# A change to a kernel

A Trainium2 kernel in Tile. Each change is traced through the code before it is run; then its result is given, and at the end why.

## The inputs

The reference program's inputs, by name, type and shape:

~~~text
L0_attn_x: float32 [4, 512, 256]
L0_attn_norm1_w: float32 [256]
L0_attn_wq: float32 [256, 128]
L0_attn_wk: float32 [256, 128]
L0_attn_wv: float32 [256, 256]
L0_attn_w_ig: float32 [256, 8]
L0_attn_b_ig: float32 [8]
L0_attn_w_fg: float32 [256, 8]
L0_attn_b_fg: float32 [8]
L0_attn_w_og: float32 [256, 256]
L0_attn_mh_w: float32 [256]
L0_attn_w_out: float32 [256, 256]
L0_attn_norm2_w: float32 [256]
L0_attn_w_gate: float32 [256, 1024]
L0_attn_w_up: float32 [256, 1024]
L0_attn_w_down: float32 [1024, 256]
L0_ffn_Wg: float32 [704, 256]
L0_ffn_Wu: float32 [704, 256]
L0_ffn_Wd: float32 [256, 704]
L0_ffn_Wr: float32 [8, 256]
L0_ffn_Ag: float32 [8, 16, 256]
L0_ffn_Bg: float32 [8, 704, 16]
L0_ffn_Au: float32 [8, 16, 256]
L0_ffn_Bu: float32 [8, 704, 16]
L0_ffn_Ad: float32 [8, 16, 704]
L0_ffn_Bd: float32 [8, 256, 16]
L1_attn_weight_qkv: float32 [768, 256]
L1_attn_weight_out: float32 [256, 256]
L1_ffn_w_gate: float32 [256, 1024]
L1_ffn_w_up: float32 [256, 1024]
L1_ffn_w_down: float32 [1024, 256]
~~~

## The kernel

This version passes the check below. Parts that the changes do not touch are left out, as marked.

~~~python
from contextlib import ExitStack
import concourse.bass as bass
import concourse.tile as tile
from concourse import mybir
from concourse.masks import make_identity
from concourse._compat import with_exitstack
F32 = mybir.dt.float32
AF = mybir.ActivationFunctionType
ALU = mybir.AluOpType
AX = mybir.AxisListType
P = 128
B, S, D = 4, 512, 256
NJ = S // P
KD = D // P
H, DQK, DV = 8, 16, 32
FF, NF = 1024, 1024 // P
DFF = 704
FCH = [(c * P, min(P, DFF - c * P)) for c in range((DFF + P - 1) // P)]
NFC = len(FCH)
E, R, K_TOP = 8, 16, 2
CAP = 15.0
LORA_SCALE = 2.0
AH, ADH = 16, 16
LOWEST = -3.0e38
FAR = 3.0e4
@with_exitstack
def layers_kernel(ctx: ExitStack, tc: tile.TileContext, io: dict, out: bass.AP):
    nc = tc.nc
    x_d = io["x"]
    const = ctx.enter_context(tc.tile_pool(name="const", bufs=1))
    wts = ctx.enter_context(tc.tile_pool(name="wts", bufs=1))
    xres = ctx.enter_context(tc.tile_pool(name="xres", bufs=1))
    dram = ctx.enter_context(tc.tile_pool(name="dram", bufs=2, space=bass.MemoryType.DRAM))
    psum = ctx.enter_context(tc.tile_pool(name="psum", bufs=1, space=bass.MemoryType.PSUM))
    count = [0]
    def n_of(ap):
        n = 1
        for m in ap.shape[1:]:
            n *= m
        return n
    class Clock:
        SILU = (AF.Silu,)
        ANY = (AF.Square, AF.Copy, AF.Identity)
        def __init__(self):
            self.free = dict.fromkeys(("pe", "dve", "act", "pool", "sp", "dma"), 0.0)
            self.spans, self.before, self.rings = {}, {}, {}
            self.banks, self.held = [None] * 7, set()
            self.table = self.array = None
            self.stalls = []
        def ring(self, t, key, n):
            names = self.rings.setdefault(key, [])
            names.append(t[:].tensor.name)
            if len(names) > n:
                self.before[names[-1]] = names[-1 - n]
        def bank_free(self, i):
            name = self.banks[i]
            if name is None:
                return 0.0
            spans = self.spans.get(name)
            if name in self.held or not spans or spans[-1][4] == "pe":
                return 1e9
            return max(max(s[2], s[3]) for s in spans)
        def take_bank(self, t):
            i = min(range(7), key=self.bank_free)
            name = t[:].tensor.name
            if self.banks[i] is not None:
                self.before[name] = self.banks[i]
            self.banks[i] = name
        def room(self, n):
            return sorted(self.bank_free(i) for i in range(7))[n - 1]
        def part(self, ap):
            if ap.space == bass.MemoryType.DRAM:
                return 0, 1 << 40
            step = ap.ap[0][0]
            lo = ap.offset % step if step else ap.offset
            return lo, lo + 1 + sum(abs(st) * (n - 1) for st, n in ap.ap[1:])
        def known(self, name):
            if name not in self.spans:
                end = 0.0
                if name in self.before:
                    end = max((max(s[2], s[3]) for s in self.known(self.before[name])), default=0.0)
                self.spans[name] = [(0, 1 << 40, end, end, "")]
            return self.spans[name]
        def ready(self, *aps, reads=False, but=None):
            t = 0.0
            for ap in aps:
                lo, hi = self.part(ap)
                for s in self.known(ap.tensor.name):
                    if s[0] < hi and lo < s[1] and s[4] != but:
                        t = max(t, s[2], s[3] if reads else 0.0)
            return t
        def over(self, *aps):
            return self.ready(*aps, reads=True)
        def took(self, kind, op, out, ins, args, start):
            n = max([n_of(out), *(n_of(i) for i in ins)])
            if kind == "pool":
                if ALU.pow in args:
                    return 0.38 + 0.158 * n
                return 0.1 + n * (0.0022 if op == "tensor_tensor" else 0.001)
            scalars = [i for i in ins if n_of(i) == 1 and n > 1]
            if kind == "act":
                return 0.2 + 0.00083 * n + 0.08 * bool(scalars)
            if op == "tensor_tensor_scan":
                return 0.15 + 0.0025 * n
            if op == "reciprocal":
                return 0.15 + 0.0063 * n
            data = [i for i in ins if i not in scalars]
            here = all(str(i.space) == str(data[0].space) == "SB" for i in data) if data else False
            us = 0.15 + 0.00106 * n + 0.06 * bool(scalars)
            if here and op.startswith("tensor_scalar") or op == "tensor_copy" and here:
                us = 0.15 + 0.0006 * n
            elif here and len(data) > 1 and all(i.dtype == mybir.dt.bfloat16 for i in data):
                us = 0.15 + 0.00053 * n
            if here and (len(data) > 1 or op.startswith("tensor_scalar")) and n > 64:
                us += max(0.0, min(us, self.free["pool"] - start))
            return us
        def issue(self, kind, op, args, kw, us=None, what=None):
            operands = [*args, *kw.values()]
            aps = [o for o in operands if hasattr(o, "tensor") and hasattr(o, "offset")]
            out, ins = aps[0], aps[1:]
            if "out" in kw:
                out = kw["out"]
                ins = [i for i in aps if i is not out]
            start = max(self.free[kind], self.ready(out, reads=True, but=kind),
                        self.ready(*ins, but=kind))
# ... lines 126 to 145 left out
        def dma(self, out, in_, us):
            start = max(self.free["sp"], self.over(out), self.ready(in_))
            self.free["sp"] = start + 0.05
            self.free["dma"] = max(start, self.free["dma"]) + us
            end = self.free["dma"] + 2.0
            for ap, w, r in ((out, end, 0.0), (in_, 0.0, end)):
                self.known(ap.tensor.name).append((*self.part(ap), w, r, "dma"))
    clock = Clock()
    def new(pool, shape, tag, bufs=None, dtype=F32):
        count[0] += 1
        kw = {} if bufs is None else {"bufs": bufs}
        t = pool.tile(shape, dtype, tag=tag, name=f"{tag}_{count[0]}", **kw)
        clock.ring(t, (id(pool), tag), bufs or (2 if tag in ("xn", "xnT") else 1))
        return t
    def mm_ps(name):
        count[0] += 1
        t = psum.tile([P, 512], F32, tag="mm", bufs=7, name=f"{name}_{count[0]}")
        clock.take_bank(t)
        return t
    def acc_ps():
        return new(psum, [P, 512], "acc", 1)
    class InOrder:
        def __init__(self, engine, kind):
            self.engine, self.kind = engine, kind
        def __getattr__(self, name):
            f = getattr(self.engine, name)
            def run(*args, **kw):
                if self.kind != "pe":
                    clock.issue(self.kind, name, args, kw)
                return tc.keep_in_program_order(f(*args, **kw))
            return run
    pe, dve, act, pool = (InOrder(e, k) for e, k in (
        (nc.tensor, "pe"), (nc.vector, "dve"), (nc.scalar, "act"), (nc.gpsimd, "pool")))
    class Flow:
        def __init__(self):
            self.streams = []
        @property
        def now(self):
            return clock.free["pe"]
        def add(self, gen, wait=0.0):
            self.streams.append([self.now + wait, gen])
        def step(self, s):
            t = next(s[1], None)
            if t is None:
                self.streams.remove(s)
            else:
                s[0] = t
        def idle(self, t, why=""):
            if t > self.now:
                clock.stalls.append((self.now, t - self.now, "idle " + why))
                clock.free["pe"] = t
        def soon(self, us=0.5):
            return self.now + us
        def wait(self, *aps, banks=0, over=False):
            while True:
                t = clock.ready(*aps, reads=over)
                room = clock.room(banks) if banks else 0.0
                if room > 1e8:
                    room = self.soon()
                yield max(t, room)
                if not banks or clock.room(banks) <= self.now:
                    return
        def run(self, main):
            for t in main:
                while True:
                    s = min(self.streams, key=lambda s: s[0], default=None)
                    if s is not None and (s[0] <= self.now or t > self.now and s[0] < t):
                        self.idle(s[0], s[1].__name__)
                        self.step(s)
                    elif t > self.now:
                        self.idle(t, main.__name__)
                    else:
                        break
        def until(self, done):
            while not done():
                s = min(self.streams, key=lambda s: s[0])
                self.idle(s[0], s[1].__name__)
                self.step(s)
    flow = Flow()
    def mm(out, lhsT, rhs, start, stop, at_once=1, **kw):
        array = (lhsT.shape[0], n_of(lhsT))
        us = 2 * max(0.107, n_of(rhs) * 0.00084) / at_once + 0.1 * (array != clock.array)
        clock.array = array
        clock.issue("pe", "matmul", (out, lhsT, rhs), {}, us)
        pe.matmul(out, lhsT, rhs, start=start, stop=stop, **kw)
    def transpose(out, in_, eye):
        array = (in_.shape[0], n_of(in_))
        us = 0.11 + 0.1 * (array != clock.array)
        clock.array = array
        clock.issue("pe", "transpose", (out, in_, eye), {}, us)
        pe.transpose(out, in_, eye)
    def dma(out, in_, us):
        nc.sync.dma_start(out=out, in_=in_)
        clock.dma(out, in_, us)
    def load(t, src):
        dma(t, src, n_of(t) * t.shape[0] * 4 / 0.25e6)
        return t
    def weight(name, n, tag=None, width=None):
        d = io[name]
        kk = d.shape[0] // P
        t = new(wts, [P, width or kk * n], tag or name)[:, 0 : kk * n].rearrange(
            "p (k n) -> p k n", n=n)
        return load(t, d.rearrange("(k p) n -> p k n", p=P))
    def column(name):
        t = new(const, [P, KD], name)
        return load(t, io[name].rearrange("(k p) -> p k", p=P))
    x_sb = []
    def load_x(j):
        t = new(xres, [P, B, D], f"x{j}")
        x_sb.append(load(t, x_d[:, j * P : (j + 1) * P, :].rearrange("b p d -> p b d")))
# ... lines 256 to 267 left out
    agT = weight("AgT", E * R)
    auT = weight("AuT", E * R)
    load_x(1)
    w_og = weight("w_og", D)
    wguT = new(wts, [P, 2, KD, DFF], "wguT")
    for n, name in enumerate(("WgT", "WuT")):
        load(wguT[:, n, :, :], io[name].rearrange("(k p) n -> p k n", p=P))
    lora = new(wts, [P, 2 * DFF + (NFC + 1) * E * R], "lora")
# ... lines 276 to 282 left out
        for half in range(2):
# ... lines 284 to 289 left out
    w_out = weight("w_out", D)
    norm2_c = column("norm2_w")
    w_gate = weight("w_gate", FF)
    w_up = weight("w_up", FF)
    w_down = weight("w_down", D)
    for j in range(2, NJ):
        load_x(j)
    ident = new(const, [P, P], "ident")
    make_identity(nc, ident)
    ones = new(const, [B * H, P], "ones")
    nc.gpsimd.memset(ones, 1.0)
    mhalf = new(const, [P, B * H], "mhalf")
    nc.gpsimd.memset(mhalf, -0.5)
    parity = new(const, [P, 2], "parity")
    nc.vector.tensor_reduce(
        parity, ident.rearrange("p (a b c) -> p b a c", a=4, b=2, c=16), AX.XY, ALU.add
    )
    nc.vector.tensor_scalar_mul(parity, parity, DQK**-0.5)
    before = new(const, [P, E, E], "before")
    nc.gpsimd.memset(before, 1.0)
    nc.gpsimd.affine_select(
        out=before, in_=before, pattern=[[1, E], [-1, E]], compare_op=ALU.is_gt,
        fill=0.0, base=0, channel_multiplier=0,
    )
    late = new(const, [P, P], "late")
    nc.gpsimd.memset(late, 0.0)
    nc.gpsimd.affine_select(
        out=late, in_=late, pattern=[[1, P]], compare_op=ALU.is_ge, fill=FAR, base=0,
        channel_multiplier=-1)
    own_head = new(const, [P, H, DV + 1], "own_head")
    nc.gpsimd.memset(own_head, 1.0)
    for base, step in ((0, -DQK), (DQK - 1, DQK)):
        nc.gpsimd.affine_select(
            out=own_head, in_=own_head, pattern=[[step, H], [0, DV + 1]], compare_op=ALU.is_ge,
            fill=0.0, base=base, channel_multiplier=1 if step < 0 else -1)
    def inv_sqrt(o, i):
        n = i.shape[1]
        pool.tensor_tensor(out=o, in0=i, in1=mhalf[:, 0:n], op=ALU.pow)
    def layernorm(pool, x, xn):
        stats = new(pool, [P, NJ, 6], "stats", 2)
        mv = new(pool, [P, NJ, 2], "mv", 2)
        rstd = new(pool, [P, NJ], "rstd", 2)
        for j in range(NJ):
            dve.bn_stats(stats[:, j, :], x[:, j, :])
            dve.bn_aggr(mv[:, j, :], stats[:, j, :])
        dve.tensor_scalar(rstd, mv[:, :, 1], 1e-5, None, ALU.add)
        inv_sqrt(rstd, rstd)
        for j in range(NJ):
            dve.tensor_scalar(
                xn[:, j, :], x[:, j, :], mv[:, j, 0:1], rstd[:, j : j + 1], ALU.subtract, ALU.mult
            )
        return mv, rstd
    def transposed(src, dst, k, scale=None):
        pt = mm_ps("pt")
        for i in range(B):
            transpose(pt[:, i * P : (i + 1) * P], src(i, k), ident)
        if scale is None:
            act.copy(dst[:, k, :], pt)
        else:
            act.mul(dst[:, k, :], pt, scale[:, k : k + 1])
    def project(ps, w, xT, lo, n):
        for k in range(KD):
            mm(ps[0:n, :], w[:, k, lo : lo + n], xT[:, k, :], start=(k == 0), stop=(k == KD - 1))
    both = ctx.enter_context(tc.tile_pool(name="both", bufs=2))
    xTs = {}
    def front_rows(j):
        xn = new(both, [P, B, D], "xn")
        layernorm(both, x_sb[j], xn)
        xT = new(both, [P, KD, S], "xnT")
        for k in range(KD):
            yield from flow.wait(xn, banks=1)
            transposed(lambda l, k: xn[:, l, k * P : (k + 1) * P], xT, k)
        yield from flow.wait(xT)
        xTs[j] = xT
    with ExitStack() as l0:
        wk0 = l0.enter_context(tc.tile_pool(name="l0", bufs=1))
        sm = l0.enter_context(tc.tile_pool(name="l0s", bufs=1))
        HB = H * B
        W = H * (DV + 1)
        def tmp():
            return new(wk0, [P, 512], "tmp", 7)
        def cols_of(i):
            return slice(i * P, (i + 1) * P)
        def by_head(t):
            return t.rearrange("p (h d) -> p h d", h=H)
        carry = {}
        state = [new(wk0, [P, H, DV + 1], f"state{b}") for b in range(B)]
        xns, rrs, xnTs, h2Ts, routes = {}, {}, {}, {}, {}
        attended, routed, mixed, added, passed = set(), set(), set(), set(), {-1}
        def front(j):
            xn = new(both, [P, B, D], "xn")
            mv, rstd = layernorm(both, x_sb[j], xn)
            rr = new(sm, [P, B], "rr", 2)
            dve.tensor_tensor(rr, rstd, rstd, ALU.mult)
            dve.tensor_tensor(rr, rr, mv[:, :, 1], ALU.mult)
            dve.tensor_scalar(rr, rr, 1e-6, None, ALU.add)
            inv_sqrt(rr, rr)
            xnT = new(both, [P, KD, S], "xnT")
            for k in range(KD):
                yield from flow.wait(xn, banks=1)
                transposed(lambda i, k: xn[:, i, k * P : (k + 1) * P], xnT, k)
            xns[j], rrs[j], xnTs[j] = xn, rr, xnT
            yield from flow.wait(xnT, banks=1)
            lg = mm_ps("lg")
            for b in range(B):
                for k in range(KD):
                    mm(lg[:, b * E : (b + 1) * E], xnT[:, k, cols_of(b)], wrT[:, k, :],
                       start=(k == 0), stop=(k == KD - 1))
            yield from flow.wait(lg)
            pr = new(sm, [P, B, E], "pr")
            dve.tensor_copy(pr, lg[:, 0 : B * E].rearrange("p (b e) -> p b e", e=E))
            st = new(sm, [P, B], "pst")
            dve.tensor_reduce(st, pr, AX.X, ALU.max)
            dve.tensor_tensor(pr, pr, st.unsqueeze(2).to_broadcast([P, B, E]), ALU.subtract)
            act.activation(pr, pr, AF.Exp)
            yield from flow.wait(pr)
            dve.tensor_reduce(st, pr, AX.X, ALU.add)
            dve.reciprocal(st, st)
            dve.tensor_tensor(pr, pr, st.unsqueeze(2).to_broadcast([P, B, E]), ALU.mult)
            own = pr.unsqueeze(3).to_broadcast([P, B, E, E])
            other = pr.unsqueeze(2).to_broadcast([P, B, E, E])
            gt, eq = (tmp()[:, 0 : B * E * E].rearrange("p (b e f) -> p b e f", e=E, f=E)
                      for _ in range(2))
            dve.tensor_tensor(gt, other, own, ALU.is_gt)
            dve.tensor_tensor(eq, other, own, ALU.is_equal)
            dve.tensor_tensor(
                eq, eq, before.unsqueeze(1).to_broadcast([P, B, E, E]), ALU.mult)
            dve.tensor_tensor(gt, gt, eq, ALU.add)
            rank = new(sm, [P, B, E], "rank")
            dve.tensor_reduce(rank, gt, AX.X, ALU.add)
            routes[j] = pr, rank
            routed.add(j)
        def mlstm(j):
# ... lines 423 to 483 left out
            if not first:
                for b in range(B):
                    yield from flow.wait(qs, state[b], banks=1)
                    h_ps = mm_ps("h_ps")
                    mm(h_ps[:, 0:W], qs[:, cols_of(b)], state[b].rearrange("p h d -> p (h d)"),
# ... lines 489 to 516 left out
            for s in range(2):
                t = new(wk0, [P, H // 2, S], "ct", 2)
                dma(t, by_parity[s].partition_broadcast(P), 3.0)
                ct.append(t)
            yield from flow.wait(*([fm_row] if last else [fm_row, m_end]), banks=1)
            t_ps = mm_ps("t_ps")
            for n, row in enumerate((g_row, fm_row, m_row)):
# ... lines 524 to 545 left out
                dve.tensor_tensor(dec[:, sub_n, :, :], carry["all"], m_all, ALU.subtract)
# ... lines 547 to 549 left out
            def spread_dec(n, b):
                return dec[:, n, :, b : b + 1].to_broadcast([P, H, DV + 1])
# ... lines 552 to 557 left out
            def pass_on():
                k_tok = new(wk0, [P, B, P], "qs")
                yield from flow.wait(kT, banks=1)
                kt_ps = mm_ps("kt_ps")
                for b in range(B):
                    transpose(kt_ps[:, cols_of(b)], kT[:, cols_of(b)], ident)
                act.copy(k_tok, kt_ps.rearrange("p (b c) -> p b c", c=P))
                for b in range(B):
                    wv = new(wk0, [P, H, DV + 1], "wv", 2)
                    pool.tensor_tensor(
                        out=wv, in0=va[:, b, :, :], in1=spread_dec(new_n, b), op=ALU.mult)
                    if not first:
                        pool.tensor_tensor(
                            out=state[b], in0=state[b], in1=spread_dec(sub_n, b), op=ALU.mult)
                    yield from flow.wait(wv, k_tok, banks=1)
                    st_ps = mm_ps("st_ps")
                    mm(st_ps[:, 0:W], k_tok[:, b, :], wv.rearrange("p h d -> p (h d)"),
                       start=True, stop=True)
                    got = by_head(st_ps[:, 0:W])
                    if first:
                        dve.tensor_tensor(state[b], got, own_head, ALU.mult)
                    else:
                        own = new(wk0, [P, H, DV + 1], "wv", 2)
                        dve.tensor_tensor(own, got, own_head, ALU.mult)
                        pool.tensor_tensor(out=state[b], in0=state[b], in1=own, op=ALU.add)
                passed.add(j)
            if not last:
                flow.add(pass_on(), 1)
            def weighted(s, r0):
                hp = mm_ps("hp")
                for r in (r0, r0 + 1):
                    for b in range(B):
                        lo = ((r - r0) * B + b) * (DV + 1)
                        mm(hp[:, lo : lo + DV + 1], ct[s][:, r, cols_of(b)], va[:, b, 2 * r + s, :],
                           start=True, stop=True)
                for r in (r0, r0 + 1):
                    lo = (r - r0) * B * (DV + 1)
                    got = hp[:, lo : lo + B * (DV + 1)].rearrange("p (b d) -> p b d", b=B)
                    to = hr[:, :, 2 * r + s, :]
                    if first:
                        dve.tensor_copy(to, got)
                    else:
                        dve.tensor_tensor(to, got, to, ALU.add)
            for s in range(2):
                for r in range(H // 2):
                    yield from flow.wait(ct[s])
                    h = 2 * r + s
                    for b in range(B):
                        dve.scalar_tensor_tensor(
                            ct[s][:, r, cols_of(b)], ct[s][:, r, cols_of(b)],
                            g_col[:, h, b : b + 1], late, ALU.subtract, ALU.max)
                yield from flow.wait(ct[s])
                act.activation(ct[s], ct[s], AF.Exp, scale=-1.0)
            for s in range(2):
                yield from flow.wait(ct[s], banks=4)
                qks = [mm_ps("qk") for _ in range(H // 2)]
                for b in range(B):
                    for r, qk in enumerate(qks):
                        mm(qk[:, cols_of(b)], kT[32 * r : 32 * r + 32, cols_of(b)],
                           qm[32 * r : 32 * r + 32, s, cols_of(b)], start=True, stop=True,
                           at_once=4)
                for r, qk in enumerate(qks):
                    dve.tensor_tensor(ct[s][:, r, :], qk, ct[s][:, r, :], ALU.mult)
                for r in range(0, H // 2, 2):
                    yield from flow.wait(ct[s][:, r : r + 2, :], banks=1)
                    weighted(s, r)
            if first:
                for k in range(KD):
                    pool.tensor_scalar(
                        w_out[:, k, :], w_out[:, k, :], mh_c[:, k : k + 1], 0.5, ALU.mult,
                        ALU.mult)
            sg = new(wk0, [P, KD, S], "qm")
            for k in range(KD):
                yield from flow.wait(banks=1)
                o_ps = mm_ps("o_ps")
                project(o_ps, w_og, hinT, k * P, P)
                act.activation(sg[:, k, :], o_ps, AF.Tanh, scale=0.5)
            yield from flow.wait(hr)
            den = new(sm, [P, B, H], "den")
            dve.scalar_tensor_tensor(
                den, hr[:, :, :, DV], -1.0, hr[:, :, :, DV], ALU.mult, ALU.max)
            dve.tensor_tensor(den, den, em, ALU.max)
            dve.reciprocal(den, den)
            hn = new(wk0, [P, B, H, DV], "normed")
            hv = hr[:, :, :, 0:DV]
            act.activation(hn, hv, AF.Square)
            yield from flow.wait(hn)
# ... lines 645 to 696 left out
            h2Ts[j] = h2T
        def add_down(xb, bp, terms):
            yield from flow.wait(banks=1)
            yp = mm_ps("yp")
            for i in range(2):
                for n, (a, lo, w) in enumerate(terms):
                    if n % 4 == 0 and i == 0:
                        yield from flow.wait(*(t[0] for t in terms[n : n + 4]))
                    elif n % 4 == 0:
                        yield 0
                    mm(yp[:, i * D : (i + 1) * D], a[:, lo + i * P : lo + (i + 1) * P], w,
                       start=(n == 0), stop=(n == len(terms) - 1))
            xv = xb[:, bp : bp + 2, :].rearrange("p b d -> p (b d)")
            dve.tensor_tensor(xv, yp, xv, ALU.add)
        def mlp(j):
            h2T, xb = h2Ts[j], x_sb[j]
            aT = []
            for f in range(NF):
                yield from flow.wait(h2T, banks=1)
                gp = mm_ps("gp")
                project(gp, w_gate, h2T, f * P, P)
                sl = tmp()
                act.activation(sl, gp, AF.Silu)
                yield from flow.wait(banks=1)
                up = mm_ps("up")
                project(up, w_up, h2T, f * P, P)
                aT.append(new(wk0, [P, S], "hid", 10))
                dve.tensor_tensor(aT[f], up, sl, ALU.mult)
            def down():
                for bp in range(0, B, 2):
                    yield from add_down(
                        xb, bp, [(aT[f], bp * P, w_down[:, f, :]) for f in range(NF)])
                added.add(j)
            flow.add(down())
        def experts(j):
            T = S // 2
            xnT, xb = xnTs[j], x_sb[j]
            pr, rank = routes[j]
            def spread(src):
                t = tmp().rearrange("p (b e r) -> p b e r", e=E, r=R)
                pool.tensor_copy(t, src.unsqueeze(3).to_broadcast([P, B, E, R]))
                yield from flow.wait(t, banks=1)
                ps = mm_ps("spread")
                for b in range(B):
                    transpose(
                        ps[:, cols_of(b)], t[:, b, :, :].rearrange("p e r -> p (e r)"), ident)
                return ps
            low = []
            for n, w in enumerate((agT, auT)):
                yield from flow.wait(xnT, banks=1)
                lp = mm_ps("lp")
                project(lp, w, xnT, 0, P)
                t = tmp()
                act.mul(t, lp, LORA_SCALE)
                low.append(t)
            rank_ps = yield from spread(rank)
            rankT = new(wk0, [P, S], "rankT")
            act.copy(rankT, rank_ps)
            for n in range(2):
                own = new(wk0, [P, K_TOP, S], f"low{n}")
                for s in range(K_TOP):
                    dve.scalar_tensor_tensor(
                        own[:, s, :], rankT, float(s), low[n], ALU.is_equal, ALU.mult)
                pool.tensor_tensor(
                    out=own[:, 1, :], in0=own[:, 1, :], in1=own[:, 0, :], op=ALU.subtract)
                low[n] = own
            def slots(t):
                return t.rearrange("p (s n) -> p s n", s=K_TOP)
            def here(half):
                return slice(half * T, (half + 1) * T)
            last = NFC - 1
            pair = [(half * (P // 2), half, last) for half in range(2)]
            order = [pair] + [[(0, half, c)] for half in range(2) for c in range(last)]
            def products(ps, parts, step):
                for m in range(2):
                    for k in range(KD if step == 0 else 1):
                        for r0, half, c in parts:
                            f0, n = FCH[c]
                            o = ps[r0 : r0 + n, m * T : (m + 1) * T]
                            if step == 0:
                                mm(o, wguT[:, m, k, f0 : f0 + n], xnT[:, k, here(half)],
                                   start=(m == k == 0), stop=False, at_once=len(parts),
                                   skip_group_check=True)
                            else:
                                mm(o, (bgT, buT)[m][:, f0 : f0 + n],
                                   low[m][:, step - 1, here(half)], start=False,
                                   stop=(step == 2 and m == 1), at_once=len(parts),
                                   skip_group_check=True)
            def gated(ps, to):
                sl = new(wk0, [P, T], "sl", 3)
                act.activation(sl, ps[:, 0:T], AF.Silu)
                dve.tensor_tensor(to, ps[:, T:], sl, ALU.mult)
            rooms, hb, he, dps = {}, {}, {}, {}
            ended = set()
            def finish(half):
                t = tmp()
                for s in range(K_TOP):
                    dve.scalar_tensor_tensor(
                        slots(t)[:, s, :], rankT[:, here(half)], float(s), wT[:, here(half)],
                        ALU.is_equal, ALU.mult)
                yield from flow.wait(dps[half])
                dve.tensor_tensor(t, dps[half], t, ALU.mult)
                dw = new(wk0, [P, T], "dw", 1)
                dve.tensor_tensor(dw, slots(t)[:, 0, :], slots(t)[:, 1, :], ALU.add)
                ended.add(half)
                terms = [(hb[half, c], 0, wdT[:, c, :]) for c in range(last)]
                yield from add_down(
                    xb, 2 * half, [*terms, (hb["pair"], 0, wdT[:, last + half, :]), (dw, 0, bdT)])
                if half == 1:
                    mixed.add(j)
            for i in range(len(order) + 4):
                if i < len(order):
                    yield from flow.wait(xnT, banks=1)
                    rooms[i] = mm_ps("chunk")
                    clock.held.add(rooms[i].tensor.name)
                    products(rooms[i], order[i], 0)
                    if i == 0:
                        hb["pair"] = new(wk0, [P, T], "hb_pair")
                        to = hb["pair"]
                    else:
                        _, half, c = order[i][0]
                        if c % 2 == 0:
                            pairs = new(wk0, [P, 2, T], "hid", 10)
                        to = hb[half, c] = pairs[:, c % 2, :]
                    gated(rooms[i], to)
                if i == 1:
                    w_ps = yield from spread(pr)
                    wT = new(wk0, [P, S], "wT")
                    act.mul(wT, w_ps, LORA_SCALE)
                for step in (1, 2):
                    n = i - step
                    if not 0 <= n < len(order):
                        continue
                    if step == 1:
                        he[n] = new(wk0, [P, 512], "he_pair") if n == 0 else tmp()
                    yield clock.over(rooms[n])
                    yield clock.ready(*(low[m][:, step - 1, :] for m in range(2)))
                    products(rooms[n], order[n], step)
                    gated(rooms[n], slots(he[n])[:, step - 1, :])
                    if step == 2:
                        clock.held.discard(rooms[n].tensor.name)
                n = i - 4
                if 0 < n < len(order):
                    _, half, c = order[n][0]
                    if c == 0:
                        flow.until(lambda: half == 0 or 0 in ended)
                        dps[half] = acc_ps()
                        yield clock.over(dps[half])
                    yield clock.ready(he[n])
                    mm(dps[half], adT[:, c, :], he.pop(n), start=(c == 0), stop=False)
                    if c == last - 1:
                        yield 0
                        mm(dps[half], adT[:, last + half, :], he[0], start=False, stop=True)
                        flow.add(finish(half))
        def main():
            for j in range(NJ):
                flow.until(lambda: j in routed and (j == 0 or j - 1 in mixed))
                if j + 1 < NJ:
                    flow.add(following(j + 1))
                yield from experts(j)
                if j > 0:
                    flow.until(lambda: j - 1 in attended)
                    yield from mlp(j - 1)
            flow.until(lambda: NJ - 1 in attended)
            flow.add(front_rows(0))
            yield from mlp(NJ - 1)
        def following(j):
            yield flow.soon(30)
            while j >= 2 and j - 2 not in attended:
                yield flow.soon()
            yield from front(j)
        def attention_of_all():
            for j in range(NJ):
                while j not in xnTs or (j >= 2 and j - 2 not in added):
                    yield flow.soon()
                yield from mlstm(j)
                attended.add(j)
        flow.add(front(0))
        flow.add(attention_of_all())
        flow.run(main())
        flow.until(lambda: not flow.streams)
    qkvT = weight("qkvT", 3 * D, "WdT", (NFC + 1) * D)
    f_gate = weight("f_gate", FF, "wguT", 4 * DFF)
    f_up = weight("f_up", FF, "lora", 2 * DFF + (NFC + 1) * E * R)
    f_down = weight("f_down", D, "w_gate")
    aoT = weight("aoT", D, "w_out")
    with ExitStack() as l1:
        wk1 = l1.enter_context(tc.tile_pool(name="l1", bufs=1))
        sm = l1.enter_context(tc.tile_pool(name="l1s", bufs=1))
        outs, halves = {}, {}
        def attend_rows(j, q, k, v):
            sc = new(sm, [P, B, B, AH], "sc", 2)
            pool.memset(sc, LOWEST)
            for l in range(B):
                m = l + 1
                pd = new(wk1, [P, B, D], "pd", 2)
                pool.tensor_tensor(
                    out=pd[:, 0:m, :], in0=k[:, 0:m, :],
                    in1=q[:, l : l + 1, :].to_broadcast([P, m, D]), op=ALU.mult)
                yield from flow.wait(pd)
                dve.tensor_reduce(
# ... lines 898 to 923 left out
        def sparsified(j, hs, hm, aT):
            BF = mybir.dt.bfloat16
            def flags(n, tag, bufs=2):
                return new(wk1, [P, n, S], tag, bufs, BF)
            yield from flow.wait(hm)
            c0123 = flags(2, "c0123")
            dve.tensor_tensor(c0123, hm[:, 0:4:2, :], hm[:, 1:4:2, :], ALU.is_ge)
            yield flow.soon()
            c0213 = flags(2, "c0213")
            dve.tensor_tensor(c0213, hm[:, 0:2, :], hm[:, 2:4, :], ALU.is_ge)
            yield flow.soon()
            rest = flags(2, "rest", 1)
            c12, d30 = rest[:, 0, :], rest[:, 1, :]
            dve.tensor_tensor(c12, hm[:, 1, :], hm[:, 2, :], ALU.is_ge)
            dve.tensor_tensor(d30, hm[:, 3, :], hm[:, 0, :], ALU.is_gt)
            yield flow.soon()
            t03, t21 = flags(2, "t03", 1), flags(2, "t21", 1)
            dve.tensor_tensor(t03, c0123, c0213, ALU.add)
            dve.tensor_tensor(
                t21, c0213, rest[:, 0:1, :].to_broadcast([P, 2, S]), ALU.add)
            yield flow.soon()
            keep = new(wk1, [P, 4, S], "keep", 2, BF)
            for n, (t, other, op) in enumerate((
                    (t03[:, 0, :], d30, ALU.is_gt), (t21[:, 1, :], c0123[:, 0, :], ALU.is_gt),
                    (t21[:, 0, :], c0123[:, 1, :], ALU.is_le), (t03[:, 1, :], d30, ALU.is_le))):
                dve.tensor_tensor(keep[:, n, :], t, other, op)
            yield flow.soon()
            for n in range(0, 4, 2):
                dve.tensor_tensor(
                    aT[:, n : n + 2, :], keep[:, n : n + 2, :], hs[:, n : n + 2, :], ALU.mult)
                yield flow.soon()
            halves.setdefault(j, []).append(aT)
        def finish_rows(j):
            xt = x_sb[j]
            while j not in outs:
                yield flow.soon()
            o = outs[j]
            oT = new(wk1, [P, KD, S], "oT", 1)
            for k in range(KD):
                yield from flow.wait(o, banks=1)
                transposed(lambda l, k: o[:, l, k * P : (k + 1) * P], oT, k)
            while len(halves.get(j, ())) < 2:
                yield flow.soon()
            terms = [(oT[:, k, :], aoT[:, k, :]) for k in range(KD)]
            terms += [(a[:, n, :], f_down[:, 4 * i + n, :])
                      for i, a in enumerate(halves[j]) for n in range(4)]
            for lp in range(0, B, 2):
                yield from flow.wait(banks=1)
                yp = mm_ps("yp")
                for l in (lp, lp + 1):
                    for n, (a, w) in enumerate(terms):
                        if n % 5 == 0:
                            yield from flow.wait(*(t[0] for t in terms[n : n + 5]))
                        mm(yp[:, (l - lp) * D : (l - lp + 1) * D], a[:, l * P : (l + 1) * P], w,
                           start=(n == 0), stop=(n == len(terms) - 1))
                xv = xt[:, lp : lp + 2, :].rearrange("p l d -> p (l d)")
                dve.tensor_tensor(xv, yp, xv, ALU.add)
            dma(out[:, j * P : (j + 1) * P, :].rearrange("l p d -> p l d"), xt, 2.0)
        def rows(j):
            xT = xTs[j]
            q, k, v = (new(wk1, [P, B, D], n, 1) for n in "qkv")
            for l in range(B):
                yield from flow.wait(xT, banks=2)
                qk_ps, v_ps = mm_ps("qk_ps"), mm_ps("v_ps")
                for ps, lo, n in ((qk_ps, 0, 2 * D), (v_ps, 2 * D, D)):
                    yield 0
                    for kk in range(KD):
                        mm(ps[:, 0:n], xT[:, kk, l * P : (l + 1) * P], qkvT[:, kk, lo : lo + n],
                           start=(kk == 0), stop=(kk == KD - 1))
                act.mul(q[:, l, :], qk_ps[:, 0:D], ADH**-0.5)
                act.copy(k[:, l, :], qk_ps[:, D : 2 * D])
                act.copy(v[:, l, :], v_ps[:, 0:D])
            flow.add(attend_rows(j, q, k, v))
            if j + 1 < NJ:
                flow.add(front_rows(j + 1), 10)
            for f0 in range(0, NF, 4):
# ... lines 1000 to 1007 left out
                    yield from flow.wait(banks=1)
                    up = mm_ps("up")
                    project(up, f_up, xT, (f0 + n) * P, P)
                    dve.tensor_tensor(hs[:, n, :], up, hs[:, n, :], ALU.mult)
                    act.activation(hm[:, n, :], hs[:, n, :], AF.Abs)
                flow.add(sparsified(j, hs, hm, aT))
            flow.add(finish_rows(j))
        def all_rows():
            for j in range(NJ):
                flow.until(lambda: j in xTs)
                yield from rows(j)
        flow.run(all_rows())
        flow.until(lambda: not flow.streams)
def kernel(**inputs):
    import numpy as np
# ... lines 1023 to 1045 left out
    for n, v in laid.items():
        v = np.ascontiguousarray(v)
        arrays[f"in_{n}"] = v
        io[n] = nc.dram_tensor(f"in_{n}", v.shape, mybir.dt.from_np(v.dtype), kind="ExternalInput").ap()
    out = nc.dram_tensor("out_0", (B, S, D), F32, kind="ExternalOutput").ap()
# ... lines 1051 to 1055 left out
~~~

## The check

Each version is built for the chip and then run in the instruction-level simulator with its race detector on. The run must end, and the outputs must be finite and agree with the reference within bounds. A version can fail by a data race, a semaphore race, a deadlock, NaN or inf, wrong values, a read of memory that it has not written, or a refusal by the build. The simulator fills memory that was never written with NaN and refuses most reads of bytes that still belong to an earlier tile. Tile gives a tile its slot at its first write; tiles of one tag take their slots in the order in which the code first writes them, while other ready work may be reordered; a deadlock over slots is found when the kernel is built.

## Change 1, to the kernel above

~~~diff
--- before.py
+++ after.py
@@ -96,7 +96,8 @@
             if kind == "pool":
                 if ALU.pow in args:
                     return 0.38 + 0.158 * n
-                return 0.1 + n * (0.0022 if op == "tensor_tensor" else 0.001)
+                per = {"tensor_tensor": 0.0022, "affine_select": 0.0014}
+                return 0.1 + n * per.get(op, 0.001)
             scalars = [i for i in ins if n_of(i) == 1 and n > 1]
             if kind == "act":
                 return 0.2 + 0.00083 * n + 0.08 * bool(scalars)
@@ -182,8 +183,8 @@
         @property
         def now(self):
             return clock.free["pe"]
-        def add(self, gen, wait=0.0):
-            self.streams.append([self.now + wait, gen])
+        def add(self, gen, wait=0.0, after=False):
+            self.streams.append([self.now + wait, gen, after])
         def step(self, s):
             t = next(s[1], None)
             if t is None:
@@ -205,10 +206,12 @@
                 yield max(t, room)
                 if not banks or clock.room(banks) <= self.now:
                     return
+        def next(self):
+            return min(self.streams, key=lambda s: (max(s[0], self.now), s[2], s[0]), default=None)
         def run(self, main):
             for t in main:
                 while True:
-                    s = min(self.streams, key=lambda s: s[0], default=None)
+                    s = self.next()
                     if s is not None and (s[0] <= self.now or t > self.now and s[0] < t):
                         self.idle(s[0], s[1].__name__)
                         self.step(s)
@@ -218,7 +221,7 @@
                         break
         def until(self, done):
             while not done():
-                s = min(self.streams, key=lambda s: s[0])
+                s = self.next()
                 self.idle(s[0], s[1].__name__)
                 self.step(s)
     flow = Flow()
@@ -311,11 +314,6 @@
         out=before, in_=before, pattern=[[1, E], [-1, E]], compare_op=ALU.is_gt,
         fill=0.0, base=0, channel_multiplier=0,
     )
-    late = new(const, [P, P], "late")
-    nc.gpsimd.memset(late, 0.0)
-    nc.gpsimd.affine_select(
-        out=late, in_=late, pattern=[[1, P]], compare_op=ALU.is_ge, fill=FAR, base=0,
-        channel_multiplier=-1)
     own_head = new(const, [P, H, DV + 1], "own_head")
     nc.gpsimd.memset(own_head, 1.0)
     for base, step in ((0, -DQK), (DQK - 1, DQK)):
@@ -374,8 +372,8 @@
             return t.rearrange("p (h d) -> p h d", h=H)
         carry = {}
         state = [new(wk0, [P, H, DV + 1], f"state{b}") for b in range(B)]
-        xns, rrs, xnTs, h2Ts, routes = {}, {}, {}, {}, {}
-        attended, routed, mixed, added, passed = set(), set(), set(), set(), {-1}
+        xns, rrs, xnTs, h2Ts, routes, lows = {}, {}, {}, {}, {}, {}
+        attended, routed, spent, mixed, added, passed = set(), set(), set(), set(), set(), {-1}
         def front(j):
             xn = new(both, [P, B, D], "xn")
             mv, rstd = layernorm(both, x_sb[j], xn)
@@ -579,33 +577,33 @@
                     else:
                         own = new(wk0, [P, H, DV + 1], "wv", 2)
                         dve.tensor_tensor(own, got, own_head, ALU.mult)
-                        pool.tensor_tensor(out=state[b], in0=state[b], in1=own, op=ALU.add)
+                        dve.tensor_tensor(state[b], state[b], own, ALU.add)
                 passed.add(j)
             if not last:
                 flow.add(pass_on(), 1)
-            def weighted(s, r0):
+            def weighted(s, r):
                 hp = mm_ps("hp")
-                for r in (r0, r0 + 1):
-                    for b in range(B):
-                        lo = ((r - r0) * B + b) * (DV + 1)
-                        mm(hp[:, lo : lo + DV + 1], ct[s][:, r, cols_of(b)], va[:, b, 2 * r + s, :],
-                           start=True, stop=True)
-                for r in (r0, r0 + 1):
-                    lo = (r - r0) * B * (DV + 1)
-                    got = hp[:, lo : lo + B * (DV + 1)].rearrange("p (b d) -> p b d", b=B)
-                    to = hr[:, :, 2 * r + s, :]
-                    if first:
-                        dve.tensor_copy(to, got)
-                    else:
-                        dve.tensor_tensor(to, got, to, ALU.add)
+                for b in range(B):
+                    mm(hp[:, b * (DV + 1) : (b + 1) * (DV + 1)], ct[s][:, r, cols_of(b)],
+                       va[:, b, 2 * r + s, :], start=True, stop=True)
+                got = hp[:, 0 : B * (DV + 1)].rearrange("p (b d) -> p b d", b=B)
+                to = hr[:, :, 2 * r + s, :]
+                if first:
+                    dve.tensor_copy(to, got)
+                else:
+                    dve.tensor_tensor(to, got, to, ALU.add)
             for s in range(2):
-                for r in range(H // 2):
+                yield from flow.wait(ct[s])
+                pool.affine_select(
+                    out=ct[s], in_=ct[s], pattern=[[0, H // 2 * B], [1, P]],
+                    compare_op=ALU.is_ge, fill=FAR, base=0, channel_multiplier=-1)
+            for s in range(2):
+                for r in range(0, H // 2, 2):
                     yield from flow.wait(ct[s])
-                    h = 2 * r + s
-                    for b in range(B):
-                        dve.scalar_tensor_tensor(
-                            ct[s][:, r, cols_of(b)], ct[s][:, r, cols_of(b)],
-                            g_col[:, h, b : b + 1], late, ALU.subtract, ALU.max)
+                    c = ct[s][:, r : r + 2, :].rearrange("p r (b t) -> p r b t", b=B)
+                    g = g_col.rearrange("p (r s) b -> p s r b", s=2)[:, s, r : r + 2, :]
+                    dve.tensor_tensor(
+                        c, c, g.unsqueeze(3).to_broadcast([P, 2, B, P]), ALU.subtract)
                 yield from flow.wait(ct[s])
                 act.activation(ct[s], ct[s], AF.Exp, scale=-1.0)
             for s in range(2):
@@ -618,9 +616,10 @@
                            at_once=4)
                 for r, qk in enumerate(qks):
                     dve.tensor_tensor(ct[s][:, r, :], qk, ct[s][:, r, :], ALU.mult)
-                for r in range(0, H // 2, 2):
-                    yield from flow.wait(ct[s][:, r : r + 2, :], banks=1)
+                for r in range(H // 2):
+                    yield from flow.wait(ct[s][:, r, :], banks=1)
                     weighted(s, r)
+                    yield flow.soon(0.4)
             if first:
                 for k in range(KD):
                     pool.tensor_scalar(
@@ -727,12 +726,13 @@
                     yield from add_down(
                         xb, bp, [(aT[f], bp * P, w_down[:, f, :]) for f in range(NF)])
                 added.add(j)
-            flow.add(down())
-        def experts(j):
-            T = S // 2
-            xnT, xb = xnTs[j], x_sb[j]
+            flow.add(down(), after=True)
+        def routing(j):
+            while j not in routed or j > 0 and j - 1 not in spent:
+                yield flow.soon()
+            xnT = xnTs[j]
             pr, rank = routes[j]
-            def spread(src):
+            def spread(src, name):
                 t = tmp().rearrange("p (b e r) -> p b e r", e=E, r=R)
                 pool.tensor_copy(t, src.unsqueeze(3).to_broadcast([P, B, E, R]))
                 yield from flow.wait(t, banks=1)
@@ -740,26 +740,36 @@
                 for b in range(B):
                     transpose(
                         ps[:, cols_of(b)], t[:, b, :, :].rearrange("p e r -> p (e r)"), ident)
-                return ps
-            low = []
-            for n, w in enumerate((agT, auT)):
+                to = new(wk0, [P, S], name)
+                if src is rank:
+                    act.copy(to, ps)
+                else:
+                    act.mul(to, ps, LORA_SCALE)
+                return to
+            rankT = yield from spread(rank, "rankT")
+            low = [new(wk0, [P, K_TOP, S], f"low{n}") for n in range(2)]
+            for own, w in zip(low, (agT, auT)):
                 yield from flow.wait(xnT, banks=1)
                 lp = mm_ps("lp")
                 project(lp, w, xnT, 0, P)
-                t = tmp()
-                act.mul(t, lp, LORA_SCALE)
-                low.append(t)
-            rank_ps = yield from spread(rank)
-            rankT = new(wk0, [P, S], "rankT")
-            act.copy(rankT, rank_ps)
-            for n in range(2):
-                own = new(wk0, [P, K_TOP, S], f"low{n}")
-                for s in range(K_TOP):
+                act.mul(own[:, 1, :], lp, LORA_SCALE)
+            wT = yield from spread(pr, "wT")
+            for s in range(K_TOP):
+                for own in low:
+                    yield from flow.wait(own)
                     dve.scalar_tensor_tensor(
-                        own[:, s, :], rankT, float(s), low[n], ALU.is_equal, ALU.mult)
+                        own[:, s, :], rankT, float(s), own[:, 1, :], ALU.is_equal, ALU.mult)
+            for own in low:
                 pool.tensor_tensor(
                     out=own[:, 1, :], in0=own[:, 1, :], in1=own[:, 0, :], op=ALU.subtract)
-                low[n] = own
+            lows[j] = low, rankT, wT
+        def routing_of_all():
+            for j in range(NJ):
+                yield from routing(j)
+        def experts(j):
+            T = S // 2
+            xnT, xb = xnTs[j], x_sb[j]
+            low, rankT, wT = lows[j]
             def slots(t):
                 return t.rearrange("p (s n) -> p s n", s=K_TOP)
             def here(half):
@@ -788,12 +798,7 @@
                 dve.tensor_tensor(to, ps[:, T:], sl, ALU.mult)
             rooms, hb, he, dps = {}, {}, {}, {}
             ended = set()
-            def finish(half):
-                t = tmp()
-                for s in range(K_TOP):
-                    dve.scalar_tensor_tensor(
-                        slots(t)[:, s, :], rankT[:, here(half)], float(s), wT[:, here(half)],
-                        ALU.is_equal, ALU.mult)
+            def finish(half, t):
                 yield from flow.wait(dps[half])
                 dve.tensor_tensor(t, dps[half], t, ALU.mult)
                 dw = new(wk0, [P, T], "dw", 1)
@@ -819,10 +824,6 @@
                             pairs = new(wk0, [P, 2, T], "hid", 10)
                         to = hb[half, c] = pairs[:, c % 2, :]
                     gated(rooms[i], to)
-                if i == 1:
-                    w_ps = yield from spread(pr)
-                    wT = new(wk0, [P, S], "wT")
-                    act.mul(wT, w_ps, LORA_SCALE)
                 for step in (1, 2):
                     n = i - step
                     if not 0 <= n < len(order):
@@ -835,22 +836,29 @@
                     gated(rooms[n], slots(he[n])[:, step - 1, :])
                     if step == 2:
                         clock.held.discard(rooms[n].tensor.name)
+                        if n == len(order) - 1:
+                            spent.add(j)
                 n = i - 4
                 if 0 < n < len(order):
                     _, half, c = order[n][0]
                     if c == 0:
                         flow.until(lambda: half == 0 or 0 in ended)
                         dps[half] = acc_ps()
+                        weight = tmp()
+                        for s in range(K_TOP):
+                            dve.scalar_tensor_tensor(
+                                slots(weight)[:, s, :], rankT[:, here(half)], float(s),
+                                wT[:, here(half)], ALU.is_equal, ALU.mult)
                         yield clock.over(dps[half])
                     yield clock.ready(he[n])
                     mm(dps[half], adT[:, c, :], he.pop(n), start=(c == 0), stop=False)
                     if c == last - 1:
                         yield 0
                         mm(dps[half], adT[:, last + half, :], he[0], start=False, stop=True)
-                        flow.add(finish(half))
+                        flow.add(finish(half, weight), after=True)
         def main():
             for j in range(NJ):
-                flow.until(lambda: j in routed and (j == 0 or j - 1 in mixed))
+                flow.until(lambda: j in lows)
                 if j + 1 < NJ:
                     flow.add(following(j + 1))
                 yield from experts(j)
@@ -872,6 +880,7 @@
                 yield from mlstm(j)
                 attended.add(j)
         flow.add(front(0))
+        flow.add(routing_of_all())
         flow.add(attention_of_all())
         flow.run(main())
         flow.until(lambda: not flow.streams)
@@ -1011,7 +1020,7 @@
                     dve.tensor_tensor(hs[:, n, :], up, hs[:, n, :], ALU.mult)
                     act.activation(hm[:, n, :], hs[:, n, :], AF.Abs)
                 flow.add(sparsified(j, hs, hm, aT))
-            flow.add(finish_rows(j))
+            flow.add(finish_rows(j), after=True)
         def all_rows():
             for j in range(NJ):
                 flow.until(lambda: j in xTs)
~~~

### Trace

1. The hunks, in order.
 - `took`: a cost for `affine_select`; host arithmetic only.
 - `Flow.add/next/run/until`: a third stream field `after`, and a new pick order.
 - Constant `late` is removed.
 - New dict `lows` and new set `spent`.
 - `pass_on`: the state add moves from Pool to VectorE.
 - `weighted`: one head per PSUM tile (tag "mm"). The mask on `ct` becomes a Pool `affine_select`, and the subtraction a broadcast `tensor_tensor`.
 - `down` is queued with `after=True`.
 - `routing(j)` is split from `experts(j)`: tags "tmp", "rankT", "wT", "low0", "low1".
 - `finish` takes `weight`, now made in the main loop from tag "tmp".
 - `main` waits on `j in lows` instead of `j in routed` with `j - 1 in mixed`; `finish_rows` is queued with `after=True`.

2. Scheduler pick. The key is `(max(s[0], self.now), s[2], s[0])`. All overdue streams tie at `now`, and those with `after` False go first. Could an `after` stream starve while main runs on? An overdue `after` stream has key `(now, True, ..)`, and a future stream has a larger first element, so the overdue one is chosen whenever nothing else is due. Main advances only when the chosen stream is not due. Starvation would need other streams due without end, and their polls move by `flow.soon()`, 0.5 later. `until` with no streams would fail on None, as `min` of an empty list did; the last call, `flow.until(lambda: not flow.streams)`, ends first.

3. Mask arithmetic. Old, for t >= p: max(ct - g, 0); for t < p: at least 3.0e4. New: `compare_op=ALU.is_ge` on t - p keeps ct for t >= p and writes FAR elsewhere, then g is subtracted. The masked exponent is -(3.0e4 - g), and its exp is 0 for any moderate g. The pattern `[[0, H // 2 * B], [1, P]]` counts 16 x 128 = 2048 elements; `ct[s]` is [128, 4, 512], also 2048 contiguous, with t fastest, so index n gives t = n mod 128. That matches columns b*128 + t. The view has two free dims (4, 512) against (16, 128); counts agree, and the Trainium skill does not say whether a shape match is demanded. A small build risk remains.

4. Is the lost clamp at 0 felt? The lines producing `g_col`, `m_row` and `by_parity`, from which `ct` is filled, are left out. The row names and the carried maximum suggest a running maximum, under which the clamp trims only rounding. It is not proved by printed lines.

5. Broadcast subtraction. `g_col[:, h, b : b + 1]` was read with h = 2r + s; `"p (r s) b -> p s r b"`, s=2, gives the same h. For s = 1, r = 2: heads 5 and 7 both ways. `c` is [P, 2, 4, 128] and g broadcasts to the same shape. If `g_col` were in PSUM it would be the sole PSUM input, which the Trainium skill's PSUM page allows VectorE. Pool touches only `ct`, filled by `dma(t, by_parity...)`, so it is in SBUF.

6. `weighted(s, r)`: hp columns 0..131 in one bank, four groups, each `start=True, stop=True` on disjoint columns and read after all four. No open group loses bits. The output `hr[:, :, 2 * r + s, :]` covers each of the 8 heads once over s and r.

7. State add: Pool multiplies `state[b]` by `spread_dec`, then VectorE adds `own`. Two engines touch one tile, and Tile tracks the dependency. Both operands lie in SBUF on full partitions.

8. Routing values. `act.mul(own[:, 1, :], lp, LORA_SCALE)` writes plane 1. The s = 0 trip reads plane 1 and writes plane 0 for both tiles; s = 1 then overwrites plane 1 in place. Pool forms plane 1 minus plane 0. Steps 1 and 2 of `products` therefore see the old values, and every plane is written before it is read.

9. Single-slot tags "low0", "low1", "rankT", "wT". `routing(j)` polls until `j - 1 in spent`. NFC = 6, last = 5, order length 11. `spent` is set at n = 10, step 2, i = 12, after the last `products` reading `low`. In `experts`, the readers of `rankT` and `wT` are the `weight` lines: order[1] at i = 5 and order[6] at i = 10. Both precede i = 12, so building `weight` in the loop is what makes early reuse sound. `finish` no longer reads either tile.

10. `pr` and `rank` have one slot each. Could `front(j+1)` write them before `spread(pr)` of tile j? `following(j + 1)` is added only after `j in lows`, and `lows[j]` is set last in `routing`. No overlap.

11. "tmp", 7 slots. At i, `he[i-1]` to `he[i-4]` may be live: four. `weight` is a fifth, from i = 5 to `finish`. `front(j+1)` adds `gt` and `eq`: seven. `he[i-4]` is freed by a PE matmul needing no VectorE instruction emitted after `eq`, so six are firmly held. The routing copy of j + 1 comes after both `front(j+1)` and i = 12, when the `he` count is falling. The old `finish` also held one beside four `he`. Parts of `mlstm` are left out; two uses of "tmp" held there at that moment would be too many, and the printed lines do not show whether there are any.

12. Removal of `j - 1 in mixed`. Does anything with one slot depend on it? Candidates: "acc", "dw", "hb_pair", "he_pair". The last read of `he[0]` is emitted before `finish(1)` is added. `acc` of the next tile is first written at i = 5, some 20 µs later by the model, while `finish(1)` needs only `dps` ready to emit its read.

13. "hb_pair" is the tight one, at j = 0, where no `mlp` separates experts(0) and experts(1). `experts(1)` writes the new tile at i = 0; the old one is read in `finish(1)` by `(hb["pair"], 0, wdT[:, last + half, :])`. Can the new write be emitted first? Routing of tile 1 starts at i = 12, `finish(1)` at i = 14; routing has about 7 µs of copies, projections and transposes, `finish` about as much, so yes, it is conceivable.

14. Would that deadlock? The VectorE write of the new `hb_pair` waits for the old reader on PE. That reader needs `dw`, whose VectorE ops are emitted immediately after `flow.wait(dps[half])`. If `finish` has passed that wait, `dw` precedes the blocked write, PE proceeds through `finish`, and the slot frees. A cycle needs `finish` still at its first wait, which lasts only until the last `dps` matmul ends. Routing by then still has PE work, and `experts(1)` yields in `flow.wait(xnT, banks=1)`, where due streams run first. The cycle does not form on the modelled timing.

15. "hid", 10 slots: `finish(1)` holds 3 `pairs` and `mlp` makes 8. The eleventh live tile is aT[7], about 27 µs of PE work into `mlp`. `finish` is due well before, and step 2 shows main cannot pass a due stream.

16. Unprinted lines: whether `late` is still named in the left-out `mlstm` parts, and whether `mixed` gates the residual there. `mixed.add(j)` still happens, so such a gate would still be met.

17. Weighing: no certain fault appears. The possible ones, in order met, are a build refusal over the select's view against its pattern (step 3) and a slot deadlock in "tmp" or "hb_pair" (steps 11, 14). The riskiest new access is the early rewrite of `rankT`, `wT` and `low`, closed by `spent.add(j)` after the last step-2 product. The forecast is that the version passes, with deadlock as the leading alternative.

Verdict before the run: it passes the check (chance of passing: 66 in 100).

### Result

The version deadlocked.

~~~text
DeadlockException: Deadlock detected!
Tile WdT_869_3528 (needed by I-3529, InstDMACopy from kernel.py::241) is waiting for a slot of tag 'WdT' of pool 'wts' (bufs=1); all of that tag's slots are held by WdT_14_100.
Tile wguT_870_3530 (needed by I-3531, InstDMACopy from kernel.py::241) is waiting for a slot of tag 'wguT' of pool 'wts' (bufs=1); all of that tag's slots are held by wguT_12_94.
Tile lora_871_3532 (needed by I-3533, InstDMACopy from kernel.py::241) is waiting for a slot of tag 'lora' of pool 'wts' (bufs=1); all of that tag's slots are held by lora_13_97.
Tile w_gate_872_3534 (needed by I-3535, InstDMACopy from kernel.py::241) is waiting for a slot of tag 'w_gate' of pool 'wts' (bufs=1); all of that tag's slots are held by w_gate_19_119.
Tile w_out_873_3536 (needed by I-3537, InstDMACopy from kernel.py::241) is waiting for a slot of tag 'w_out' of pool 'wts' (bufs=1); all of that tag's slots are held by w_out_17_115.
Tile hb_pair_216_890 (needed by I-893, InstTensorTensor from kernel.py::176) is waiting for a slot of tag 'hb_pair' of pool 'l0' (bufs=1); all of that tag's slots are held by hb_pair_80_344.
If the tiles on a line above must be live at the same time, raise bufs= for their tag or give some of them another tag.
  line 1060, in kernel: with tile.TileContext(nc) as tc:
~~~

## Trying a fix

Step 13 found it, and step 14 wrongly dismissed it: `hb_pair_216`, written by I-893 in `experts(1)`, waits for `hb_pair_80`, still owed its read in `finish(1)` of tile 0. The waits on `WdT` to `w_out` follow. `main` needs the dropped `mixed` condition; no space is spent.

~~~diff
--- before.py
+++ after.py
@@ -859,5 +859,5 @@
         def main():
             for j in range(NJ):
-                flow.until(lambda: j in lows)
+                flow.until(lambda: j in lows and (j == 0 or j - 1 in mixed))
                 if j + 1 < NJ:
                     flow.add(following(j + 1))
~~~

`mixed.add(j)` follows the last matmul of `finish(1)`, so every read of the old `hb_pair` and the write of its `dw` precede the next tile's first VectorE write. Routing can still run ahead of the gate. `until` can still reach `finish`, since polling streams move into the future. No tile is added. The risk is a later slot cycle in `tmp` or `hid` that this stall hid, or an unprinted use in `mlstm`; passing is the likelier outcome. Chance of passing: 77 in 100.

The patched version passed the check.

The run confirms that ordering `finish(1)` before the next tile cures the fault for the check; the patched version was not run on a chip. "so every read of the old `hb_pair`" is too strong: `finish(0)` reads it too, and `ended.add(half)` comes before its `add_down`. No printed condition puts those reads before `mixed.add(j)`; for them the pass rests on the order that the modelled times gave, as it did before the change. The patch gives up the overlap of `finish(1)` with the next `experts`. The one-slot `dw` shares that gap between halves.

## Why change 1 failed

With one slot, and PE and VectorE each kept in program order by `tc.keep_in_program_order`, the old tile's reading matmuls must be issued before any PE work that depends on the new tile's write, and the VectorE work that they need must be issued before that write. Here `products(rooms[0], order[0], 1)` adds into the bank which the blocked VectorE instruction reads. Before the change, `j - 1 in mixed` ensured this order for `finish(1)`. The message does not name the blocking reader; the code supplies it.

On a chip. The build stops while the instructions are being ordered, so no program exists and nothing reaches a chip.

The trace in hindsight. Step 14's "If `finish` has passed that wait, `dw` precedes the blocked write, PE proceeds through `finish`" overlooked that `add_down` yields again, on `banks=1` and on its terms. Issuing `dw` early is not enough; the reading matmuls must also be issued before the PE work that depends on the blocked write. "The cycle does not form on the modelled timing" rested on estimated microseconds, although no printed condition ordered `finish(1)` before `experts(1)`.

Step 2's claim, leaned on in step 15, covers due streams only: main does pass a stream whose time lies ahead. Step 15 also skipped "hid" across `experts(0)` and `experts(1)`: six tiles each, 12 against 10, so the fifth new one needs an old one freed. Step 12 closed "acc" on modelled time: in the failing version no printed condition puts the read of `dps` in `finish(1)` before the next tile's write at i = 5. The restored wait orders that read, too.

Step 3's build refusal and step 11's "tmp" deadlock did not show; the patched version keeps those lines and passes.

To carry over. When a change drops a wait between iterations of generators whose engines keep program order, check each tag whose slots can all be held, one-slot tags first. A condition in the code, not modelled time, should issue the old tile's last reader before any work on the reader's engine that depends on the new tile's first write. What that reader still needs from the writing engine must be issued before that write. Issuing the reader before the write satisfies both, but is not required.
